# Splitting the delta and w round trip through DRAM into halves, with a new channel order and a few moved schedule pieces

A Trainium2 kernel in raw Bass, reviewed for correctness before it was run.

## The reference

~~~python
import numpy as np
import jax
import jax.numpy as jnp
def _softmax(x, axis=-1):
    return jax.nn.softmax(x, axis=axis)
def _gelu(x):
    return jax.nn.gelu(x, approximate=True)
def _silu(x):
    return jax.nn.silu(x)
def _sigmoid(x):
    return jax.nn.sigmoid(x)
def _layernorm(x, axis=-1, eps=1e-05):
    m = jnp.mean(x, axis=axis, keepdims=True)
    v = jnp.var(x, axis=axis, keepdims=True)
    return (x - m) / jnp.sqrt(v + eps)
def _scatter_add(tgt, idx, src, axis=0):
    return tgt.at[idx].add(src)
def _segment_sum(src, seg, n):
    return jax.ops.segment_sum(src, seg, n)
kernel_name = 'mk_decoder_postln_d1_seqx_r4_25ef60'
def setup_inputs(seed: int=0):
    np.random.seed(seed)
    _w = jnp.asarray
    def _rec_inputs():
        import jax
        import jax.numpy as jnp
        _rk = jax.random.key(seed)
        x = -0.0002928 + 1 * jax.random.normal(jax.random.fold_in(_rk, 1), (32, 256, 256), jnp.float32)
        _lenS = 256 - jax.random.randint(jax.random.fold_in(_rk, 7), (32,), 0, max(1, 256 // 4) + 1, jnp.int32)
        _lenS2 = 256 - jax.random.randint(jax.random.fold_in(_rk, 8), (32,), 0, max(1, 256 // 4) + 1, jnp.int32)
        _ctx_1024P = jax.random.normal(jax.random.fold_in(_rk, 11), (32, 16, 256), jnp.float32)
        _ctx_1024c = jax.random.dirichlet(jax.random.fold_in(_rk, 511), 0.3 * jnp.ones((16,), jnp.float32), (32, 256))
        _ctx_1024t = jnp.einsum('bsk,bkd->bsd', _ctx_1024c, _ctx_1024P)
        _ctx_1024t = _ctx_1024t * jax.lax.rsqrt(jnp.mean(jnp.square(_ctx_1024t)) + 1e-12) * 0.953939
        ctx_1024 = -1.39393e-06 + 0.999914 * (_ctx_1024t + 0.3 * jax.random.normal(jax.random.fold_in(_rk, 611), (32, 256, 256), jnp.float32))
        return (x, ctx_1024)
    x, ctx_1024 = _rec_inputs()
    def _L0_attn_setup():
        import jax, jax.numpy as jnp
        import numpy as np
        CHUNK = 64
        key = jax.random.key(seed)
        ks = jax.random.split(key, 8)
        d_model, d_inner, n_state, dt_rank, k = (256, 512, 16, 64, 3)
        B, L = (2, 256)
        s = 0.02
        return {'x': jax.random.normal(ks[0], (B, L, d_model), jnp.float32), 'W_in': jax.random.normal(ks[1], (2 * d_inner, d_model), jnp.float32) * s, 'b_in': jnp.zeros((2 * d_inner,), jnp.float32), 'conv_w': jax.random.normal(ks[2], (d_inner, 1, k), jnp.float32) * s, 'conv_b': jnp.zeros((d_inner,), jnp.float32), 'W_x': jax.random.normal(ks[3], (dt_rank + 2 * n_state, d_inner), jnp.float32) * s, 'W_dt': jax.random.normal(ks[4], (d_inner, dt_rank), jnp.float32) * s, 'b_dt': jnp.zeros((d_inner,), jnp.float32), 'A_log': jax.random.normal(ks[5], (d_inner, n_state), jnp.float32), 'W_out': jax.random.normal(ks[6], (d_model, d_inner), jnp.float32) * s, 'b_out': jnp.zeros((d_model,), jnp.float32)}
    _L0_attn_all = _L0_attn_setup()
    _L0_attn_in = {k: v for k, v in _L0_attn_all.items() if k in ('W_in', 'b_in', 'conv_w', 'conv_b', 'W_x', 'W_dt', 'b_dt', 'A_log', 'W_out', 'b_out')}
    del _L0_attn_all
    def _L0_xattn_setup():
        import jax, jax.numpy as jnp
        import numpy as np
        D_MODEL = 256
        N_HEADS = 16
        D_K = D_MODEL // N_HEADS
        key = jax.random.key(seed)
        ks = jax.random.split(key, 11)
        B, S = (2, 512)
        scale = 1.0 / np.sqrt(D_MODEL)
        return {'query': jax.random.normal(ks[0], (B, S, D_MODEL), jnp.float32), 'key': jax.random.normal(ks[1], (B, S, D_MODEL), jnp.float32), 'value': jax.random.normal(ks[2], (B, S, D_MODEL), jnp.float32), 'w_q': jax.random.normal(ks[3], (D_MODEL, D_MODEL), jnp.float32) * scale, 'b_q': jnp.zeros((D_MODEL,), jnp.float32), 'w_k': jax.random.normal(ks[4], (D_MODEL, D_MODEL), jnp.float32) * scale, 'b_k': jnp.zeros((D_MODEL,), jnp.float32), 'w_v': jax.random.normal(ks[5], (D_MODEL, D_MODEL), jnp.float32) * scale, 'b_v': jnp.zeros((D_MODEL,), jnp.float32), 'w_o': jax.random.normal(ks[6], (D_MODEL, D_MODEL), jnp.float32) * scale, 'b_o': jnp.zeros((D_MODEL,), jnp.float32)}
    _L0_xattn_all = _L0_xattn_setup()
    _L0_xattn_in = {k: v for k, v in _L0_xattn_all.items() if k in ('w_q', 'b_q', 'w_k', 'b_k', 'w_v', 'b_v', 'w_o', 'b_o')}
    del _L0_xattn_all
    def _L0_ffn_setup():
        import jax, jax.numpy as jnp
        import numpy as np
        D_MODEL = 256
        D_FF = 704
        N_EXPERTS = 8
        key = jax.random.key(seed)
        k_in, k1, k2, k3 = jax.random.split(key, 4)
        scale = 0.02
        inputs = jax.random.normal(k_in, (4, N_EXPERTS * 512, D_MODEL), dtype=jnp.float32)
        w1 = jax.random.normal(k1, (N_EXPERTS, D_MODEL, D_FF), dtype=jnp.float32) * scale
        w3 = jax.random.normal(k3, (N_EXPERTS, D_MODEL, D_FF), dtype=jnp.float32) * scale
        w2 = jax.random.normal(k2, (N_EXPERTS, D_FF, D_MODEL), dtype=jnp.float32) * scale
        return {'inputs': inputs, 'w1': w1, 'w3': w3, 'w2': w2}
    _L0_ffn_all = _L0_ffn_setup()
    _L0_ffn_in = {k: v for k, v in _L0_ffn_all.items() if k in ('w1', 'w3', 'w2')}
    del _L0_ffn_all
    return {'x': x, 'ctx_1024': ctx_1024, 'L0_attn_W_in': _L0_attn_in['W_in'], 'L0_attn_b_in': _L0_attn_in['b_in'], 'L0_attn_conv_w': _L0_attn_in['conv_w'], 'L0_attn_conv_b': _L0_attn_in['conv_b'], 'L0_attn_W_x': _L0_attn_in['W_x'], 'L0_attn_W_dt': _L0_attn_in['W_dt'], 'L0_attn_b_dt': _L0_attn_in['b_dt'], 'L0_attn_A_log': _L0_attn_in['A_log'], 'L0_attn_W_out': _L0_attn_in['W_out'], 'L0_attn_b_out': _L0_attn_in['b_out'], 'L0_xattn_w_q': _L0_xattn_in['w_q'], 'L0_xattn_b_q': _L0_xattn_in['b_q'], 'L0_xattn_w_k': _L0_xattn_in['w_k'], 'L0_xattn_b_k': _L0_xattn_in['b_k'], 'L0_xattn_w_v': _L0_xattn_in['w_v'], 'L0_xattn_b_v': _L0_xattn_in['b_v'], 'L0_xattn_w_o': _L0_xattn_in['w_o'], 'L0_xattn_b_o': _L0_xattn_in['b_o'], 'L0_ffn_w1': _L0_ffn_in['w1'], 'L0_ffn_w3': _L0_ffn_in['w3'], 'L0_ffn_w2': _L0_ffn_in['w2']}
def reference(x, ctx_1024, L0_attn_W_in, L0_attn_b_in, L0_attn_conv_w, L0_attn_conv_b, L0_attn_W_x, L0_attn_W_dt, L0_attn_b_dt, L0_attn_A_log, L0_attn_W_out, L0_attn_b_out, L0_xattn_w_q, L0_xattn_b_q, L0_xattn_w_k, L0_xattn_b_k, L0_xattn_w_v, L0_xattn_b_v, L0_xattn_w_o, L0_xattn_b_o, L0_ffn_w1, L0_ffn_w3, L0_ffn_w2):
    import jax
    import jax.numpy as jnp
    def _L0_attn_ref(x, W_in, b_in, conv_w, conv_b, W_x, W_dt, b_dt, A_log, W_out, b_out):
        import jax, jax.numpy as jnp
        import numpy as np
        CHUNK = 64
        Bsz, L, _ = x.shape
        d_inner, n_state = A_log.shape
        dt_rank = W_dt.shape[1]
        k = conv_w.shape[-1]
        xr = x @ W_in.T + b_in
        xc, res = jnp.split(xr, 2, axis=-1)
        h = jnp.transpose(xc, (0, 2, 1))
        h = jax.lax.conv_general_dilated(h, conv_w, window_strides=(1,), padding=[(k - 1, 0)], dimension_numbers=('NCH', 'OIH', 'NCH'), feature_group_count=d_inner)
        h = h + conv_b[None, :, None]
        u = jax.nn.silu(jnp.transpose(h, (0, 2, 1)))
        xp = u @ W_x.T
        dlt, Bm, Cm = jnp.split(xp, [dt_rank, dt_rank + n_state], axis=-1)
        delta = jax.nn.softplus(dlt @ W_dt.T + b_dt)
        A = -jnp.exp(A_log)
        dA = jnp.exp(jnp.einsum('bld,dn->bldn', delta, A))
        dBu = jnp.einsum('bld,bln,bld->bldn', delta, Bm, u)
        nc = L // CHUNK
        dA_c = dA.reshape(Bsz, nc, CHUNK, d_inner, n_state).transpose(2, 0, 1, 3, 4)
        dBu_c = dBu.reshape(Bsz, nc, CHUNK, d_inner, n_state).transpose(2, 0, 1, 3, 4)
        C_c = Cm.reshape(Bsz, nc, CHUNK, n_state).transpose(2, 0, 1, 3)
        def step(carry, inp):
            a, bu, c = inp
            carry = a * carry + bu
            y = jnp.einsum('bkdn,bkn->bkd', carry, c)
            return (carry, y)
        init = jnp.zeros((Bsz, nc, d_inner, n_state), x.dtype)
        _, ys = jax.lax.scan(step, init, (dA_c, dBu_c, C_c))
        y = ys.transpose(1, 2, 0, 3).reshape(Bsz, L, d_inner)
        y = y * jax.nn.silu(res)
        return y @ W_out.T + b_out
    def _L0_xattn_ref(query, key, value, w_q, b_q, w_k, b_k, w_v, b_v, w_o, b_o):
        import jax, jax.numpy as jnp
        import numpy as np
        D_MODEL = 256
        N_HEADS = 16
        D_K = D_MODEL // N_HEADS
        B, S, _ = query.shape
        def proj(x, w, b):
            y = jnp.einsum('bsd,ed->bse', x, w) + b
            return y.reshape(B, -1, N_HEADS, D_K).transpose(0, 2, 1, 3)
        q = proj(query, w_q, b_q)
        k = proj(key, w_k, b_k)
        v = proj(value, w_v, b_v)
        scores = jnp.einsum('bhqd,bhkd->bhqk', q, k) / np.sqrt(D_K)
        attn = jax.nn.softmax(scores, axis=-1)
        out = jnp.einsum('bhqk,bhkd->bhqd', attn, v)
        out = out.transpose(0, 2, 1, 3).reshape(B, S, D_MODEL)
        out = jnp.einsum('bsd,ed->bse', out, w_o) + b_o
        return out
    def _L0_ffn_ref(inputs, w1, w3, w2):
        import jax, jax.numpy as jnp
        import numpy as np
        D_MODEL = 256
        D_FF = 704
        N_EXPERTS = 8
        B, T, D = inputs.shape
        E = w1.shape[0]
        C = T // E
        x = inputs.reshape(B, E, C, D)
        gate = jnp.einsum('becd,edf->becf', x, w1)
        up = jnp.einsum('becd,edf->becf', x, w3)
        h = jax.nn.silu(gate) * up
        out = jnp.einsum('becf,efd->becd', h, w2)
        return out.reshape(B, T, D)
    x = _layernorm(x + _L0_attn_ref(x, L0_attn_W_in, L0_attn_b_in, L0_attn_conv_w, L0_attn_conv_b, L0_attn_W_x, L0_attn_W_dt, L0_attn_b_dt, L0_attn_A_log, L0_attn_W_out, L0_attn_b_out), axis=-1)
    x = _layernorm(x + _L0_xattn_ref(x, ctx_1024, ctx_1024, L0_xattn_w_q, L0_xattn_b_q, L0_xattn_w_k, L0_xattn_b_k, L0_xattn_w_v, L0_xattn_b_v, L0_xattn_w_o, L0_xattn_b_o), axis=-1)
    x = _layernorm(x + _L0_ffn_ref(x, L0_ffn_w1, L0_ffn_w3, L0_ffn_w2), axis=-1)
    return x
_drawn_inputs = setup_inputs
def setup_inputs(seed=0):
    import zlib
    import numpy as np
    out = dict(_drawn_inputs(seed))
    spreads = {'L0_attn_b_in': (0.0, 0.8),
     'L0_attn_conv_b': (0.0, 0.8),
     'L0_attn_b_dt': (0.0, 0.8),
     'L0_attn_b_out': (0.0, 0.1),
     'L0_xattn_b_q': (0.0, 0.405),
     'L0_xattn_b_k': (0.0, 0.8),
     'L0_xattn_b_v': (0.0, 0.1),
     'L0_xattn_b_o': (0.0, 0.1)}
    factors = {'L0_attn_W_in': 8.0,
     'L0_attn_conv_w': 8.0,
     'L0_attn_W_x': 8.0,
     'L0_attn_W_dt': 8.0,
     'L0_attn_A_log': 8.0,
     'L0_attn_W_out': 8.0}
    for name, (base, spread) in spreads.items():
        noise = np.random.default_rng([zlib.crc32(name.encode()), seed]).standard_normal(out[name].shape)
        drawn = base * np.exp(spread * noise) if base else spread * noise
        out[name] = jnp.asarray(drawn.astype(out[name].dtype))
    for name, factor in factors.items():
        out[name] = (out[name] * factor).astype(out[name].dtype)
    return out
~~~

## The kernel before

This version passed the check below.

Parts that the change does not touch are left out, as marked.

~~~python
import math
from contextlib import ExitStack
import numpy as np
import concourse.bass as bass
from concourse import mybir
F32 = mybir.dt.float32
F32R = mybir.dt.float32r
ALU = mybir.AluOpType
ACT = mybir.ActivationFunctionType
AX = mybir.AxisListType
P = 128
B, L, D = 32, 256, 256
DI, NS, RANK, TAPS = 512, 16, 64, 3
CH = 64
NCH = L // CH
ND = DI // P
KD = D // P
TT = L // P
H, DK = 16, 16
HG = 4
NG = H // HG
SK = 96
E, FF = 8, 704
FT = (FF + P - 1) // P
FL = FF - (FT - 1) * P
FU = FF + 2 * FL
EC = L // E
ET = B * EC
EJ = ET // P
ND_PS = 4
EPS = 1e-5
CUT = 1e20
CT = 32
NU = DI // CT
QS = 4
NDA = 3
NB = 3
NH = 7
RP = 4
HC_DVE = [(1, 0), (1, 1), (3, 1), (4, 1), (5, 0), (5, 1), (6, 1), (8, 0), (9, 1), (10, 0), (10, 1), (12, 1), (14, 1)]
HC_POOL = [t for t in range(NU) if (t, 0) not in HC_DVE or (t, 1) not in HC_DVE]
NPROB = 5
NX = 4
BC = 2 * P
ARENA = (NH + NB + 4 + RP) * QS * L
EXP_LN = "natural_log_exp_and_others"
SLOTS = 16
O_CONV = 1
O_GATE = 2
O_SILU = 9
O_XP = 9
O_DT = 10
O_SP = 10
O_REP = 13
O_SCAN = 17
O_OUT = 36
O_N1 = 40
O_K = 31
O_X1T = 40
O_Q = 43
O_V = 44
O_LD = 48
O_S = 48
O_MT = 52
O_E = 57
O_PV = 61
O_ON = 63
O_ONT = 78
O_OF = 80
O_N2 = 82
O_X2T = 94
LATE_S = (B - 2) * H + 2
LATE_ST = (B - 2) * H - 6
# ... lines 74 to 97 left out
def run_steps(pieces, count):
    deep = max(o for o, _ in pieces) // SLOTS
    by_slot = [[(o // SLOTS, f) for o, f in pieces if o % SLOTS == s] for s in range(SLOTS)]
    for t in range(count + deep):
        for slot in by_slot:
            for steps_back, piece in slot:
                if 0 <= t - steps_back < count:
                    piece(Batch(t - steps_back))
def of_batch(dram, b):
    return dram[b.c]
class Shared:
    def __init__(self, nc, ctx, io, x2_dram, x2T_dram):
        self.io, self.x2_dram, self.x2T_dram = io, x2_dram, x2T_dram
        self.ident = ctx.enter_context(nc.sbuf_tensor("ident", [P, P], F32))
        self.arena = ctx.enter_context(nc.sbuf_tensor("arena", [P, ARENA], F32))
# ... lines 113 to 116 left out
        self.x, self.xT, self.w13_in, self.w2_in = ([ctx.enter_context(nc.semaphore(f"{n}_loaded_{i}")) for i in range(2)]
                                           for n in ("x2", "x2T", "w13", "w2"))
        self.x2_st = [ctx.enter_context(nc.semaphore(f"x2_stored_{i}")) for i in range(2)]
        self.x2T_st = ctx.enter_context(nc.semaphore("x2T_stored"))
        self.last = ctx.enter_context(nc.semaphore("last_columns_ready"))
# ... lines 122 to 127 left out
    def load_columns(self, sp, e, first, last):
        src = self.x2T_dram.rearrange("k e p t -> e p k t")[bass.ds(e, 1), :, :, first:last]
        sp.dma_start(self.x2T[:, e % 2, :, first:last],
                     src.rearrange("a p k t -> (a p) k t")).then_inc(self.xT[e % 2], 16)
    def load_w13(self, sp, e):
        e_at, full = bass.ds(e, 1), (FT - 1) * P
        for name, col, first, last in (("w1", 0, 0, FF), ("w3", FF, full, FF), ("w1", FF + FL, full, FF),
                                       ("w3", FU, 0, full)):
            src = self.io[name].rearrange("e (k p) f -> e p k f", p=P)[e_at].rearrange("a p k f -> (a p) k f")
            sp.dma_start(self.w13[:, e % 2, :, col:col + last - first],
                         src[:, :, first:last]).then_inc(self.w13_in[e % 2], 16)
    def load_w2(self, sp, e):
        e_at, full = bass.ds(e, 1), (FT - 1) * P
        src = self.io["w2"][e_at, 0:full].rearrange("a (k p) d -> (a p) k d", p=P)
        sp.dma_start(self.w2[:, e % 2, 0:FT - 1], src).then_inc(self.w2_in[e % 2], 16)
        src = self.io["w2"][e_at, full:FF].rearrange("a p d -> (a p) d")
        for first in (0, FL):
            sp.dma_start(self.w2[first:first + FL, e % 2, FT - 1], src).then_inc(self.w2_in[e % 2], 16)
def mixers(nc, io, x2_dram, scratch, shared):
    q_dram, k_dram, m_dram, d_dram, w_dram, bc_dram = scratch
    with ExitStack() as ctx:
        def sb(name, shape, dt=F32):
            return ctx.enter_context(nc.sbuf_tensor(name, shape, dt))
        def sem(name):
            return ctx.enter_context(nc.semaphore(name))
# ... lines 153 to 196 left out
        def bank(name, shape):
            return ctx.enter_context(nc.psum_tensor(name, shape, F32))
# ... lines 199 to 215 left out
        s_const_a = sem("const_set_act")
        s_xT, s_ctxT, s_xtok = sem("xT_loaded"), sem("ctxT_loaded"), sem("x_tok_loaded")
        s_conv_mm, s_conv = sem("conv_done"), sem("conv_evacuated")
        s_gate_mm, s_gate = sem("gate_done"), sem("gate_evacuated")
        s_gsilu, s_u = sem("gate_silu_done"), sem("u_ready")
        s_xp_mm, s_xp = sem("x_proj_done"), sem("x_proj_evacuated")
        s_bc_st = sem("bc_in_dram")
        s_bc = [sem(f"bc_replicated_{i}") for i in range(2)]
        s_dt_mm, s_delta, s_w = sem("dt_proj_done"), sem("delta_ready"), sem("w_ready")
        s_cut, s_d_st, s_w_st = sem("delta_cut_at_chunks"), sem("delta_in_dram"), sem("w_in_dram")
        s_rep = [sem(f"delta_w_replicated_{i}") for i in range(NU // 4)]
        s_dA, s_dBu = sem("dA_ready"), sem("dBu_ready")
        s_scan = [sem(f"half_{i}_scanned") for i in range(2)]
        s_hC, s_hC_v = sem("hC_done_pool"), sem("hC_done_dve")
        s_sum = sem("states_summed")
        s_g = sem("gated")
        s_out_mm = sem("out_proj_done")
        s_r1, s_st1, s_mv1, s_ln1 = sem("residual1"), sem("stats1"), sem("moments1"), sem("ln1_steps")
        s_x1 = sem("x1_ready")
# ... lines 235 to 240 left out
        s_s_mm, s_max = sem("scores_done"), sem("max_done")
        s_mT_mm, s_m_hi, s_m_lo = sem("max_transposed"), sem("max_high"), sem("max_low")
        s_m_dram, s_m_row = sem("max_in_dram"), sem("max_rows_loaded")
        s_st_mm, s_exp = sem("scoresT_done"), sem("probs_ready")
# ... lines 245 to 261 left out
        N_WEIGHTS = len(weights)
        N_ROWS = 3
        N_CONV = 5 + TAPS * KD
        N_SET = N_CONV + 2
        STACK_DMAS = 9
# ... lines 267 to 269 left out
        def _(sp):
# ... lines 271 to 281 left out
            def load_x(b):
                src = of_batch(io["xT"], b)
                wait_all(sp, (s_conv_mm, ND, b.back(1), ND), (s_gate_mm, ND, b.back(1), ND))
                sp.dma_start(xT[:, :, TAPS - 1:], src).then_inc(s_xT, 16)
                if not b.back(1):
                    load_weights()
            def bc_load(b):
                wait_all(sp, (s_bc_st, 16, b, 16), (s_hC, len(HC_POOL), b.back(2), len(HC_POOL)),
                         (s_hC_v, len(HC_DVE), b.back(2), len(HC_DVE)))
                rows = bc_dram[b.par].rearrange("(j a q) t -> j (a q t)", j=4, a=2)
                for j in range(4):
                    dst = bc_r[CT * j:CT * (j + 1), b.par].rearrange("p a q t -> p (a q t)")
                    sp.dma_start(dst, rows[j].partition_broadcast(CT)).then_inc(s_bc[b.par], 16)
            def delta_store(b):
                wait_all(sp, (s_cut, 1, b, 1), *[(s, 128, b.back(2), 128) for s in s_rep])
                sp.dma_start(d_dram[b.par], delta[:].rearrange("p k t -> p (k t)")).then_inc(s_d_st, 16)
            def w_store(b):
                wait_all(sp, (s_w, 1, b, 1), *[(s, 128, b.back(2), 128) for s in s_rep])
                sp.dma_start(w_dram[b.par], u[:].rearrange("p k t -> p (k t)")).then_inc(s_w_st, 16)
            def replicate(part):
                def piece(b):
                    n = b.value(NU // RP, part)
                    cols = slice(RP * L * part, RP * L * (part + 1))
                    wait_all(sp, (s_d_st, 16, b, 16), (s_w_st, 16, b, 16))
                    if n >= 2:
                        sp.wait_ge(s_dA, 2 * RP * (n - 1))
                        sp.wait_ge(s_dBu, RP * (n - 1))
                    for tile, dram in ((delta_r, d_dram), (w_r, w_dram)):
                        src = dram[b.par].rearrange("(i s) c -> i (s c)", s=4)[:, cols]
                        for j in range(4):
                            dst = tile[CT * j:CT * (j + 1), n % 2].rearrange("p g t -> p (g t)")
                            sp.dma_start(dst, src).then_inc(s_rep[part], 16)
                return piece
            def load_x_tok(b):
                src = of_batch(io["x_tok"], b)
                wait_all(sp, (s_x2_st[b.par], 8 * X2_DMAS, b.back(NX), 8 * X2_DMAS * (2 - b.par)), (s_x2T_mm, 1, b.back(NX), 1))
                sp.dma_start(xt[:, b.c % NX], src).then_inc(s_xtok, 16)
            def load_ctx(b):
                src = of_batch(io["ctxT"], b)
                wait_all(sp, (s_k_mm, KD, b.back(1), KD), (s_v_mm, TT, b.back(1), TT))
                sp.dma_start(ctxT[:], src).then_inc(s_ctxT, 16)
            def store_parts(dram, hi, lo, done):
                def piece(b):
                    wait_all(sp, (hi, 1, b, 1), (lo, 1, b, 1),
                             *[(s, STACK_DMAS * 16, b.back(2), STACK_DMAS * 16) for s in s_stack])
                    dst = dram[b.par].rearrange("c (m p) t -> p c m t", p=P)
                    sp.dma_start(dst, parts[:].bitcast(F32)).then_inc(done, 16)
                return piece
            def load_stack(gr):
                def piece(b):
                    heads = slice(HG * gr, HG * gr + HG)
                    wait_all(sp, (s_q_dram, 16, b, 16), (s_k_dram, 16, b, 16),
                             (s_st_mm, H, b.back(1), HG * gr + HG))
                    for row in range(4):
                        rows = slice(DK * row, DK * row + DK)
                        for stack, dram, part in ((q_st, q_dram, row // 2), (k_st, k_dram, row % 2)):
                            src = dram[b.par, part].rearrange("(h i) t -> i h t", i=DK)[:, heads, :]
                            sp.dma_start(stack[rows, heads, :].bitcast(F32), src).then_inc(s_stack[gr], 16)
                    sp.dma_start(q_st[4 * DK:4 * DK + 2, heads, :].bitcast(F32),
                                 k_st[4 * DK + 2:4 * DK + 4, heads, :].bitcast(F32)).then_inc(s_stack[gr], 16)
# ... lines 342 to 357 left out
                if b.c == B - 1:
                    sp.wait_ge(s_x2T_st, 16 * (B - 1))
                    for e in range(2):
                        shared.load_columns(sp, e, ET - P, ET - EC)
            def store_x2T(b):
                dst = shared.x2T_dram.rearrange("k e p t -> p (k e) t")[:, :, EC * b.c:EC * (b.c + 1)]
                wait_all(sp, (s_x2T, 1, b, 1))
                sp.dma_start(dst, x2T[:].rearrange("p k (e t) -> p (k e) t", t=EC)).then_inc(s_x2T_st, 16)
            run_steps([
                (O_K - 2, load_ctx),
                (O_Q + 3, store_parts(q_dram, s_q_hi, s_q_lo, s_q_dram)),
                (O_REP + 13, replicate(3)),
                *[(O_LD + 11 + 6 * e, load_expert(e, shared.load_w13)) for e in range(2)],
                *[(O_LD + 14 + 6 * e, load_expert(e, shared.load_w2)) for e in range(2)],
                (O_LD + 23, load_tokens),
                (O_K + 5, store_parts(k_dram, s_k_hi, s_k_lo, s_k_dram)),
                (O_SP + 2, w_store),
                (O_OUT, load_x_tok),
                (0 + 1, load_x),
                (O_SP + 2, delta_store),
                (O_XP + 2, bc_load),
                (O_REP + 1, replicate(0)),
                (O_REP + 7, replicate(2)),
                *[(O_LD + HG * gr - 2, load_stack(gr)) for gr in range(NG)],
                (O_X2T + 3, load_columns),
                (O_X2T + 3, store_x2T),
                (O_REP + 6, replicate(1)),
            ], B)
            sp.wait_ge(s_q_dram, 16 * B)
            sp.wait_ge(s_k_dram, 16 * B)
            sp.wait_ge(s_m_dram, 16 * B * NG)
            sp.wait_ge(s_d_st, 16 * B)
            sp.wait_ge(s_w_st, 16 * B)
            sp.wait_ge(s_bc_st, 16 * B)
        @block.gpsimd
        def _(pool):
            nc.gpsimd.memset(k_st[4 * DK:SK].bitcast(F32), 0.0).then_inc(s_const_p, 1)
            pool.wait_ge(s_const_p, 1)
            nc.gpsimd.memset(q_st[4 * DK:SK].bitcast(F32), 0.0).then_inc(s_const_p, 1)
            pool.wait_ge(s_const_p, 2)
            nc.gpsimd.memset(v[:], 1.0).then_inc(s_const_p, 1)
            pool.wait_ge(s_const_p, 3)
            nc.gpsimd.memset(k_st[4 * DK:4 * DK + 2].bitcast(F32), 1.0).then_inc(s_const_p, 1)
            pool.wait_ge(s_const_v, N_SET)
            def w_piece(b):
                pool.wait_ge(s_delta, b.value(2, 2))
                pool.wait_ge(s_xp_mm, b.value(1, 1))
                pool.tensor_tensor(u[:], u[:], delta[:], ALU.mult).then_inc(s_w, 1)
                pool.wait_ge(s_w, b.value(1, 1))
                starts = delta[:].rearrange("p k (c t) -> p k c t", t=CH)[:, :, :, 0:1]
                nc.gpsimd.memset(starts, CUT).then_inc(s_cut, 1)
            def dBu_piece(t):
                def piece(b):
                    n = b.value(NU, t)
                    pool.wait_ge(s_rep[t // 4], b.value(128, 128))
                    pool.wait_ge(s_bc[b.par], b.same_parity(64))
                    if n >= NB:
                        pool.wait_ge(s_scan[1], n - NB + 1)
                    pool.tensor_tensor(dBu[:, n % NB], w_r[:, n // RP % 2, t % RP].unsqueeze(1).to_broadcast([P, QS, L]),
                                       bc_r[:, b.par, 0], ALU.mult).then_inc(s_dBu, 1)
                return piece
            def hC_piece(t):
                def piece(b):
                    n = b.value(NU, t)
                    halves = [half for half in range(2) if (t, half) not in HC_DVE]
                    states = slice(2 * halves[0], 2 * halves[-1] + 2)
                    pool.wait_ge(s_scan[halves[-1]], n + 1)
                    pool.tensor_tensor(h[:, n % NH, states], h[:, n % NH, states], bc_r[:, b.par, 1, states],
                                       ALU.mult).then_inc(s_hC, 1)
                return piece
            run_steps([
                *[(O_SCAN + t - 1, dBu_piece(t)) for t in range(NU)],
                (O_SP + 2, w_piece),
                *[(O_SCAN + t + 1, hC_piece(t)) for t in HC_POOL],
            ], B)
        @block.scalar
        def _(act):
            nc.scalar.preload_act_table_set(EXP_LN)
            act.wait_ge(s_bias_ld, 16 * len(bias_parts))
            act.wait_ge(s_const_v, N_ROWS)
            nc.scalar.activation(bias[:], rows, ACT.Copy).then_inc(s_const_a, 1)
            nc.scalar.activation(a_neg[:], a_neg[:], ACT.Exp).then_inc(s_const_a, 1)
            def conv_evac(half):
                def piece(b):
                    act.wait_ge(s_conv_mm, b.value(ND, 2 * half + 2))
                    if b.back(1):
                        act.wait_ge(s_w_st, b.back(1).value(16, 16))
                    nc.scalar.activation(u[:, 2 * half:2 * half + 2], a_ps[:], ACT.Copy).then_inc(s_conv, 1)
                return piece
            def gate_evac(half):
                def piece(b):
                    act.wait_ge(s_gate_mm, b.value(ND, 2 * half + 2))
                    if b.back(2):
                        act.wait_ge(s_g, b.back(2).value(ND, 2 * half + 2))
                    nc.scalar.activation(gate[:, b.par, 2 * half:2 * half + 2], f_ps[:], ACT.Copy).then_inc(s_gate, 1)
                return piece
# ... lines 454 to 473 left out
            def xp_evac(b):
                act.wait_ge(s_xp_mm, b.value(1, 1))
                if b.back(1):
                    act.wait_ge(s_dt_mm, b.back(1).value(ND, ND))
                    act.wait_ge(s_bc_st, b.back(1).value(16, 16))
                nc.scalar.activation(xp[0:RANK + 2 * NS], a_ps[0:RANK + 2 * NS, 0, :], ACT.Copy).then_inc(s_xp, 1)
            def softplus(b):
                if not b.back(1):
                    act.wait_ge(s_const_v, N_SET)
                    act.wait_ge(s_const_p, 4)
                if b.back(1):
                    act.wait_ge(s_w, b.back(1).value(1, 1))
                    act.wait_ge(s_d_st, b.back(1).value(16, 16))
                for half, ps in enumerate((a_ps, f_ps)):
                    act.wait_ge(s_dt_mm, b.value(ND, 2 * half + 2))
                    nc.scalar.activation(delta[:, 2 * half:2 * half + 2], ps[:], ACT.Softplus).then_inc(s_delta, 1)
                nc.scalar.preload_act_table_set(EXP_LN)
            def decay(t, half):
                def piece(b):
                    n = b.value(2 * NU, 2 * t + half)
                    act.wait_ge(s_rep[t // 4], b.value(128, 128))
                    if n >= NDA:
                        b_was, rest = divmod(n - NDA, 2 * NU)
                        was = divmod(rest, 2)
                        if was in HC_DVE:
                            act.wait_ge(s_hC_v, len(HC_DVE) * b_was + HC_DVE.index(was) + 1)
                        else:
                            act.wait_ge(s_scan[was[1]], NU * b_was + was[0] + 1)
                    for q in range(2):
                        last = nc.scalar.activation(
                            dA[n % NDA][:, q], delta_r[:, n // (2 * RP) % 2, t % RP], ACT.Exp, scale=a_neg[:, t, 2 * half + q:2 * half + q + 1])
                    last.then_inc(s_dA, 1)
                return piece
# ... lines 507 to 571 left out
            def x2T_evac(b):
# ... lines 573 to 579 left out
                nc.scalar.activation(x2T[:], a_ps[:], ACT.Copy).then_inc(s_x2T, 1)
            def max_high(gr):
                def piece(b):
                    act.wait_ge(s_mT_mm, b.value(NG, gr + 1))
# ... lines 584 to 600 left out
                def piece(b):
                    act.wait_ge(s_m_dram, b.value(NG * 16, 16 * gr + 16))
                    act.wait_ge(s_s_mm, b.value(H, HG * gr + HG))
                    dst = q_st[4 * DK:4 * DK + 2, HG * gr:HG * gr + HG, :].rearrange("p h t -> p (h t)")
                    act.dma_start(dst.bitcast(F32), m_dram[gr]).then_inc(s_m_row, 16)
                return piece
            run_steps([
                (O_SP + 1, softplus),
                (O_V + 1, v_evac),
                (O_SILU, silu),
                *[(O_GATE + 4 * half + 2, later_gate_evac(half)) for half in range(2)],
                (O_SP + 2, first_gate),
                (O_K + 1, high(s_k_mm, s_k_hi, s_q_dram, 1)),
                (O_N2 + 3, store_x2),
                *[(O_SCAN + t - 1, decay(t, 0)) for t in range(NU)],
                *[(O_MT + HG * gr + 2, max_store(gr)) for gr in range(NG)],
                *[(O_MT + HG * gr + 3, max_load(gr)) for gr in range(NG)],
                (O_XP + 1, xp_evac),
                *[(O_MT + HG * gr + 1, max_high(gr)) for gr in range(NG)],
                (O_N2, norm(1, s_mv2, s_ln2, s_x2)),
                *[(O_CONV + 4 * half + 3, conv_evac(half)) for half in range(2)],
                (O_ONT - 1, onT_evac),
                *[(O_PV + HG * gr + 1, oT_evac(gr)) for gr in range(NG)],
                (O_XP + 1, bc_store),
                (O_Q + 1, high(s_q_mm, s_q_hi, s_k_dram, 0)),
                *[(O_SCAN + t - 1, decay(t, 1)) for t in range(NU)],
                *[(O_E + hd, softmax_exp(hd)) for hd in range(H)],
                (O_X1T, x1T_evac),
                (O_X2T, x2T_evac),
                (O_N1 - 3, norm(0, s_mv1, s_ln1, s_x1)),
            ], B)
        @block.vector
        def _(dve):
            nc.vector.memset(xT[:, :, 0:TAPS - 1], 0.0).then_inc(s_const_v, 1)
            nc.vector.memset(eps, EPS).then_inc(s_const_v, 1)
            dve.wait_ge(s_bias_ld, 16 * len(bias_parts))
            nc.vector.tensor_tensor(rows, rows, row_scales, ALU.mult).then_inc(s_const_v, 1)
            dve.wait_ge(s_conv_ld, 32)
            for tap in range(TAPS):
                for k in range(KD):
                    nc.vector.tensor_tensor(w_conv[:, tap, k], w_xc[:, 2 * k:2 * k + 2].rearrange("p q t -> p (q t)"),
                                            conv_rows[:, tap * DI:(tap + 1) * DI], ALU.mult).then_inc(s_const_v, 1)
            dve.wait_ge(s_const_a, 1)
            for first, last, cols in ((0, 96, BC), (96, P, 2 * BC)):
                nc.vector.scalar_tensor_tensor(out=bias[first:last, 0:cols], in0=bias[first:last, 0:cols].bitcast(F32),
                                               scalar=odd[first:last], in1=rows[first:last, 0:cols],
                                               op0=ALU.mult, op1=ALU.add).then_inc(s_const_v, 1)
            nc.vector.memset(xp[RANK + 2 * NS:RANK + 2 * NS + 1], 1.0).then_inc(s_const_v, 1)
            dve.wait_ge(s_const_a, 2)
            nc.vector.tensor_scalar(a_neg[:], a_neg[:], -1.0, None, ALU.mult).then_inc(s_const_v, 1)
            dve.wait_ge(s_const_v, N_SET)
            dve.wait_ge(s_const_p, 4)
            dve.wait_ge(s_const, 16 * N_WEIGHTS)
            def scan(t, half):
                def piece(b):
                    n = b.value(NU, t)
# ... lines 657 to 665 left out
                    nc.vector.tensor_tensor_scan(
                        dst, decays, dBu[:, n % NB, 2 * half:2 * half + 2].rearrange("p q t -> p (q t)"),
                        0.0, ALU.mult, ALU.add).then_inc(s_scan[half], 1)
                return piece
            def hC_piece(t, half):
                def piece(b):
# ... lines 672 to 676 left out
                    nc.vector.tensor_tensor(
                        h[:, n % NH, 2 * half:2 * half + 2], state[:],
                        bc_r[:, b.par, 1, 2 * half:2 * half + 2], ALU.mult).then_inc(s_hC_v, 1)
                return piece
            def gating(m):
                def piece(b):
                    dve.wait_ge(s_sum, b.value(ND, m + 1))
                    dve.wait_ge(s_gsilu, b.value(1, 1))
                    if b.back(1):
                        dve.wait_ge(s_out_mm, b.back(1).value(TT, TT))
                    nc.vector.tensor_tensor(g[:, m], y_ps[:, 0:L], gate[:, b.par, m], ALU.mult).then_inc(s_g, 1)
                return piece
            def residual(i, s_mm, src_ps, s_r, s_st, s_mv, s_steps, s_in, per_batch):
# ... lines 690 to 717 left out
            def max_low(gr):
                def piece(b):
                    dve.wait_ge(s_m_hi, b.value(NG, gr + 1))
                    nc.vector.scalar_tensor_tensor(out=m_rows[:, gr % 2, 1], in0=y_ps[0:HG * TT, L:], scalar=-1.0,
                                                   in1=m_rows[:, gr % 2, 0].bitcast(F32), op0=ALU.mult,
                                                   op1=ALU.subtract).then_inc(s_m_lo, 1)
                return piece
            def head_norm(gr):
                def piece(b):
                    dve.wait_ge(s_on_mm, b.value(NG, gr + 1))
                    src = f_ps[:, 1, :].rearrange("p (a h i) -> p a h i", a=TT, h=HG)
                    if gr:
                        dve.wait_ge(s_on, b.value(NG, gr))
                    else:
                        if b.back(1):
                            dve.wait_ge(s_on, b.back(1).value(NG, NG))
                    nc.vector.reciprocal(rsum[:], src[:, :, :, DK]).then_inc(s_rsum, 1)
                    dve.wait_ge(s_rsum, b.value(NG, gr + 1))
                    if b.back(1):
                        dve.wait_ge(s_onT_mm, b.back(1).value(1, 1))
                    dst = on[:, :, HG * DK * gr:HG * DK * (gr + 1)].rearrange("p a (h i) -> p a h i", i=DK)
                    nc.vector.tensor_tensor(dst, src[:, :, :, 0:DK],
                                            rsum[:].unsqueeze(3).to_broadcast([P, TT, HG, DK]),
                                            ALU.mult).then_inc(s_on, 1)
                return piece
            run_steps([
                *[(O_SCAN + t, scan(t, 0)) for t in range(NU)],
                (O_OF + 1, residual(1, s_of_mm, a_ps, s_r2, s_st2, s_mv2, s_ln2, s_x1, TT)),
                (O_K + 1, low(s_k_hi, s_k_lo)),
                (O_OUT + 1, residual(0, s_out_mm, a_ps, s_r1, s_st1, s_mv1, s_ln1, s_xtok, 16)),
                *[(O_ON + HG * gr + 1, head_norm(gr)) for gr in range(NG)],
                *[(O_SCAN + t, scan(t, 1)) for t in range(NU)],
                *[(O_SCAN + t, hC_piece(t, half)) for t, half in HC_DVE],
                *[(O_S + hd + 1, row_max(hd)) for hd in range(H)],
                *[(O_SCAN + 4 * m + 6, gating(m)) for m in range(ND)],
                (O_Q + 1, low(s_q_hi, s_q_lo)),
                *[(O_MT + HG * gr + 1, max_low(gr)) for gr in range(NG)],
            ], B)
        @block.tensor
        def _(pe):
            pe.wait_ge(s_const_v, N_CONV)
# ... lines 759 to 795 left out
            def x_proj(b):
# ... lines 797 to 801 left out
                for k in range(ND):
                    i = mm(a_ps[0:RANK + 2 * NS, 0, :], w_x[:, k], u[:, k], k == 0, k == ND - 1)
                i.then_inc(s_xp_mm, 1)
                bank_a.read_by(s_xp, 1, b, 1)
            def dt_proj(m):
# ... lines 807 to 893 left out
            def scores(hd):
                def piece(b):
# ... lines 896 to 899 left out
                    if n == LATE_S + 1:
                        pe.wait_ge(s_hC_v, len(HC_DVE) * B)
                        for half in range(2):
                            pe.wait_ge(s_scan[half], NU * B)
                    out = scores_bank(n)
                    for tt in range(TT):
# ... lines 906 to 917 left out
            def scores_T(hd):
                def piece(b):
# ... lines 920 to 923 left out
                    if n == LATE_ST + 1:
                        pe.wait_ge(s_hC_v, len(HC_DVE) * B)
                        for half in range(2):
                            pe.wait_ge(s_scan[half], NU * B)
                    out = scores_T_bank(n)
                    for kt in range(TT):
# ... lines 930 to 989 left out
def experts(nc, out, shared):
    with ExitStack() as ctx:
        def sb(name, shape, dt=F32):
            return ctx.enter_context(nc.sbuf_tensor(name, shape, dt))
        def sem(name):
            return ctx.enter_context(nc.semaphore(name))
        HALF = ET // 2
# ... lines 997 to 1003 left out
        def bank(name):
            return ctx.enter_context(nc.psum_tensor(name, [P, HALF], F32))
# ... lines 1006 to 1014 left out
        OUTS = P // EC
# ... lines 1016 to 1071 left out
        def _(dve):
            nc.vector.memset(eps[:], EPS).then_inc(f_const_v, 1)
            def product(i):
                def piece(b):
# ... lines 1076 to 1083 left out
                    nc.vector.tensor_tensor(hT[first:last, i // 2, HALF * (i % 2):HALF * (i % 2 + 1)],
                                            silu[first:last, i % 2], ups[first:last], ALU.mult).then_inc(f_h, 1)
                return piece
            def shifts(b):
                dve.wait_ge(f_act, b.value(2, 2))
                nc.vector.scalar_tensor_tensor(out=shift[:], in0=tmp[:, 2], scalar=-0.5, in1=rstd[:],
                                               op0=ALU.mult, op1=ALU.mult).then_inc(f_shift, 1)
            def normalise(t):
                def piece(b):
                    dve.wait_ge(f_shift, b.value(1, 1))
                    nc.vector.tensor_scalar(x2[:, b.par, t], x2[:, b.par, t], rstd[:, t:t + 1], shift[:, t:t + 1],
                                            ALU.mult, ALU.add).then_inc(f_n, 1)
                return piece
            def residuals(b):
# ... lines 1098 to 1105 left out
            def moments(b):
# ... lines 1107 to 1112 left out
                nc.vector.scalar_tensor_tensor(out=tmp[:, 3], in0=tmp[:, 0], scalar=float(D) / 4, in1=tmp[:, 0],
                                               op0=ALU.mult, op1=ALU.mult).then_inc(f_ln, 1)
                dve.wait_ge(f_ln, b.value(5, 4))
                nc.vector.tensor_tensor(tmp[:, 4], tmp[:, 1], tmp[:, 3], ALU.add).then_inc(f_ln, 1)
# ... lines 1117 to 1127 left out
        def _(pe):
# ... lines 1129 to 1149 left out
            def down(t):
                def piece(b):
                    pe.wait_ge(f_w2[b.par], b.same_parity(48))
                    pe.wait_ge(f_h, b.value(2 * FT, 2 * FT - 2))
                    for i in range(2):
# ... lines 1155 to 1157 left out
                        else:
                            if b.back(1):
                                pe.wait_ge(f_r, b.back(1).value(EJ, EJ + n - ND_PS + 1))
                        tokens = slice(HALF * i + t * P, HALF * i + (t + 1) * P)
                        for k in range(FT - 1):
                            nc.tensor.matmul(d_ps[(2 * t + i) % ND_PS][:, 0:D], hT[:, k, tokens], w2[:, b.par, k],
                                             start=(k == 0), stop=False)
                    pe.wait_ge(f_h, b.value(2 * FT, 2 * FT))
                    for i in range(2):
                        tokens = slice(HALF * i + t * P, HALF * i + (t + 1) * P)
                        rows = slice(FL - FL * i, P - FL * i)
                        nc.tensor.matmul(d_ps[(2 * t + i) % ND_PS][:, 0:D], hT[rows, FT - 1, tokens], w2[rows, b.par, FT - 1],
                                         start=False, stop=True).then_inc(f_d_mm, 1)
# ... lines 1171 to 1173 left out
                (SLOTS + 3, down(0)),
                *[(SLOTS + 4 + t, down(t)) for t in range(1, EJ // 2)],
            ], E)
def decoder_layer(nc, io, out):
    x2_dram = nc.dram_tensor("x2_rows", (E * ET, D), F32, kind="Internal").ap()
    x2T_dram = nc.dram_tensor("x2_columns", (KD, E, P, ET), F32, kind="Internal").ap()
    q_dram = nc.dram_tensor("q_parts_dram", (2, 2, D, L), F32, kind="Internal").ap()
    k_dram = nc.dram_tensor("k_parts_dram", (2, 2, D, L), F32, kind="Internal").ap()
    m_dram = nc.dram_tensor("max_rows_dram", (NG, 2, HG * L), F32, kind="Internal").ap()
    d_dram = nc.dram_tensor("delta_dram", (2, P, ND * L), F32, kind="Internal").ap()
    w_dram = nc.dram_tensor("w_dram", (2, P, ND * L), F32, kind="Internal").ap()
    bc_dram = nc.dram_tensor("bc_dram", (2, 2 * NS, L), F32, kind="Internal").ap()
    with ExitStack() as ctx:
        shared = Shared(nc, ctx, io, x2_dram, x2T_dram)
        mixers(nc, io, x2_dram, (q_dram, k_dram, m_dram, d_dram, w_dram, bc_dram), shared)
        experts(nc, out, shared)
def layouts(inputs):
    def columns(a, *shape):
        a = np.asarray(a)
        return a.reshape(-1, P, *a.shape[1:]).swapaxes(0, 1).reshape(P, -1, *shape)
    def tokens_last(a):
        return np.asarray(a).transpose(0, 2, 1).reshape(B, KD, P, L).transpose(0, 2, 1, 3)
    i = {k.removeprefix("L0_"): np.asarray(a) for k, a in inputs.items()}
    part, block = np.meshgrid(np.arange(P), np.arange(ND))
    spread = (CT * (4 * (part % 4) + block) + part // 4).reshape(-1)
    tile_part, tile = np.meshgrid(np.arange(P), np.arange(NU), indexing="ij")
    state = QS * (tile_part // CT)[:, :, None] + np.arange(QS)
    xp_rows = np.concatenate([np.arange(RANK)] + [
        RANK + NS * c + QS * j + np.arange(QS) for j in range(NS // QS) for c in range(2)])
    lead = np.arange(L) >= TAPS - 1 - np.arange(TAPS)[:, None]
    conv_w, b_in = i["attn_conv_w"][spread, 0], i["attn_b_in"]
    rows, row_scales = np.zeros((P, 2 * P + 2 * L), np.float32), np.ones((P, 2 * P + 2 * L), np.float32)
    def bias_rows(first, per_block, block_bias):
        for m, a in enumerate(block_bias):
            rows[first + per_block * (m % 2):first + per_block * (m % 2 + 1), P * (m // 2):P * (m // 2 + 1)] = a
        for m in range(2):
            rows[first + per_block * m:first + per_block * (m + 1), 2 * P + L * m:2 * P + L * (m + 1)] = 1.0
    taps = np.concatenate([np.repeat(conv_w.T, 2, axis=0), np.repeat(i["attn_conv_b"][None, spread], 2, axis=0)])
    bias_rows(0, 2 * TAPS + 2, taps.reshape(2 * TAPS + 2, ND, P).swapaxes(0, 1))
    for m in range(ND):
        first = (2 * TAPS + 2) * (m % 2)
        row_scales[first:first + 2 * TAPS, P * (m // 2):P * (m // 2 + 1)] = b_in[spread].reshape(ND, P)[m]
        rows[first:first + 2 * TAPS, 2 * P + L * (m % 2):2 * P + L * (m % 2 + 1)] = np.repeat(lead, 2, axis=0)
    bias_rows(32, 2, b_in[DI:].reshape(ND, 1, P))
    bias_rows(64, 2, np.concatenate([i["xattn_b_q"], i["xattn_b_k"]]).reshape(4, 1, P))
    rows[96:98, 0:D], rows[96:98, D:2 * D], rows[96:98, 2 * D:2 * D + P] = i["attn_b_out"], i["xattn_b_o"], 1.0
    rows[98:100, 0:D], rows[98:100, 2 * D + P:2 * D + 2 * P] = i["xattn_b_v"], 1.0
    return {
# ... lines 1222 to 1237 left out
        "sel": np.tile(np.eye(CT, dtype=np.float32), (P // CT, 1)),
    }
def kernel(**inputs):
# ... lines 1241 to 1244 left out
    io = {k.removeprefix("in_"): nc.dram_tensor(k, a.shape, mybir.dt.from_np(a.dtype), kind="ExternalInput").ap()
          for k, a in arrays.items()}
    out = nc.dram_tensor("out", (B, L, D), F32, kind="ExternalOutput").ap()
# ... lines 1248 to 1251 left out
~~~

## The change

The softplus output `delta` and the product `w = u * delta` go through DRAM so that they can be replicated over four partition groups. Each is now computed, stored and signalled in two halves of two channel blocks, so the first replication can start before the second half is finished. The DRAM tensors become block-major and `spread` is redefined so that each replicated part comes from exactly one block. Some pieces also move within their slots to shorten stalls: `replicate(0)` on SP, `max_high(1)` on ACT and `scan(t, 1)` on DVE.

~~~diff
--- before.py
+++ after.py
@@ -221,9 +221,10 @@
         s_xp_mm, s_xp = sem("x_proj_done"), sem("x_proj_evacuated")
         s_bc_st = sem("bc_in_dram")
         s_bc = [sem(f"bc_replicated_{i}") for i in range(2)]
         s_dt_mm, s_delta, s_w = sem("dt_proj_done"), sem("delta_ready"), sem("w_ready")
-        s_cut, s_d_st, s_w_st = sem("delta_cut_at_chunks"), sem("delta_in_dram"), sem("w_in_dram")
+        s_cut, s_d_st, s_w_st = sem("delta_cut_at_chunks"), *(
+            [sem(f"{n}_half_{i}_in_dram") for i in range(2)] for n in ("delta", "w"))
         s_rep = [sem(f"delta_w_replicated_{i}") for i in range(NU // 4)]
         s_dA, s_dBu = sem("dA_ready"), sem("dBu_ready")
         s_scan = [sem(f"half_{i}_scanned") for i in range(2)]
         s_hC, s_hC_v = sem("hC_done_pool"), sem("hC_done_dve")
@@ -291,24 +292,26 @@
                 rows = bc_dram[b.par].rearrange("(j a q) t -> j (a q t)", j=4, a=2)
                 for j in range(4):
                     dst = bc_r[CT * j:CT * (j + 1), b.par].rearrange("p a q t -> p (a q t)")
                     sp.dma_start(dst, rows[j].partition_broadcast(CT)).then_inc(s_bc[b.par], 16)
-            def delta_store(b):
-                wait_all(sp, (s_cut, 1, b, 1), *[(s, 128, b.back(2), 128) for s in s_rep])
-                sp.dma_start(d_dram[b.par], delta[:].rearrange("p k t -> p (k t)")).then_inc(s_d_st, 16)
-            def w_store(b):
-                wait_all(sp, (s_w, 1, b, 1), *[(s, 128, b.back(2), 128) for s in s_rep])
-                sp.dma_start(w_dram[b.par], u[:].rearrange("p k t -> p (k t)")).then_inc(s_w_st, 16)
+            def store_half(half):
+                def piece(b):
+                    blocks = slice(2 * half, 2 * half + 2)
+                    wait_all(sp, (s_w, 2, b, half + 1), *[(s, 128, b.back(2), 128) for s in s_rep])
+                    sp.dma_start(w_dram[b.par, blocks].rearrange("k p t -> p k t"), u[:, blocks]).then_inc(s_w_st[half], 16)
+                    wait_all(sp, (s_cut, 2, b, half + 1))
+                    sp.dma_start(d_dram[b.par, blocks].rearrange("k p t -> p k t"),
+                                 delta[:, blocks]).then_inc(s_d_st[half], 16)
+                return piece
             def replicate(part):
                 def piece(b):
                     n = b.value(NU // RP, part)
-                    cols = slice(RP * L * part, RP * L * (part + 1))
-                    wait_all(sp, (s_d_st, 16, b, 16), (s_w_st, 16, b, 16))
+                    wait_all(sp, (s_d_st[part // 2], 16, b, 16), (s_w_st[part // 2], 16, b, 16))
                     if n >= 2:
                         sp.wait_ge(s_dA, 2 * RP * (n - 1))
                         sp.wait_ge(s_dBu, RP * (n - 1))
                     for tile, dram in ((delta_r, d_dram), (w_r, w_dram)):
-                        src = dram[b.par].rearrange("(i s) c -> i (s c)", s=4)[:, cols]
+                        src = dram[b.par, part].rearrange("(i s) t -> i (s t)", s=4)
                         for j in range(4):
                             dst = tile[CT * j:CT * (j + 1), n % 2].rearrange("p g t -> p (g t)")
                             sp.dma_start(dst, src).then_inc(s_rep[part], 16)
                 return piece
@@ -363,21 +366,20 @@
                 dst = shared.x2T_dram.rearrange("k e p t -> p (k e) t")[:, :, EC * b.c:EC * (b.c + 1)]
                 wait_all(sp, (s_x2T, 1, b, 1))
                 sp.dma_start(dst, x2T[:].rearrange("p k (e t) -> p (k e) t", t=EC)).then_inc(s_x2T_st, 16)
             run_steps([
+                (O_REP + 1, replicate(0)),
                 (O_K - 2, load_ctx),
                 (O_Q + 3, store_parts(q_dram, s_q_hi, s_q_lo, s_q_dram)),
                 (O_REP + 13, replicate(3)),
                 *[(O_LD + 11 + 6 * e, load_expert(e, shared.load_w13)) for e in range(2)],
                 *[(O_LD + 14 + 6 * e, load_expert(e, shared.load_w2)) for e in range(2)],
                 (O_LD + 23, load_tokens),
                 (O_K + 5, store_parts(k_dram, s_k_hi, s_k_lo, s_k_dram)),
-                (O_SP + 2, w_store),
                 (O_OUT, load_x_tok),
                 (0 + 1, load_x),
-                (O_SP + 2, delta_store),
+                *[(O_SP + 2, store_half(half)) for half in range(2)],
                 (O_XP + 2, bc_load),
-                (O_REP + 1, replicate(0)),
                 (O_REP + 7, replicate(2)),
                 *[(O_LD + HG * gr - 2, load_stack(gr)) for gr in range(NG)],
                 (O_X2T + 3, load_columns),
                 (O_X2T + 3, store_x2T),
@@ -385,10 +387,11 @@
             ], B)
             sp.wait_ge(s_q_dram, 16 * B)
             sp.wait_ge(s_k_dram, 16 * B)
             sp.wait_ge(s_m_dram, 16 * B * NG)
-            sp.wait_ge(s_d_st, 16 * B)
-            sp.wait_ge(s_w_st, 16 * B)
+            for half in range(2):
+                sp.wait_ge(s_d_st[half], 16 * B)
+                sp.wait_ge(s_w_st[half], 16 * B)
             sp.wait_ge(s_bc_st, 16 * B)
         @block.gpsimd
         def _(pool):
             nc.gpsimd.memset(k_st[4 * DK:SK].bitcast(F32), 0.0).then_inc(s_const_p, 1)
@@ -398,15 +401,18 @@
             nc.gpsimd.memset(v[:], 1.0).then_inc(s_const_p, 1)
             pool.wait_ge(s_const_p, 3)
             nc.gpsimd.memset(k_st[4 * DK:4 * DK + 2].bitcast(F32), 1.0).then_inc(s_const_p, 1)
             pool.wait_ge(s_const_v, N_SET)
-            def w_piece(b):
-                pool.wait_ge(s_delta, b.value(2, 2))
-                pool.wait_ge(s_xp_mm, b.value(1, 1))
-                pool.tensor_tensor(u[:], u[:], delta[:], ALU.mult).then_inc(s_w, 1)
-                pool.wait_ge(s_w, b.value(1, 1))
-                starts = delta[:].rearrange("p k (c t) -> p k c t", t=CH)[:, :, :, 0:1]
-                nc.gpsimd.memset(starts, CUT).then_inc(s_cut, 1)
+            def w_piece(half):
+                def piece(b):
+                    blocks = slice(2 * half, 2 * half + 2)
+                    pool.wait_ge(s_delta, b.value(2, half + 1))
+                    pool.wait_ge(s_xp_mm, b.value(1, 1))
+                    pool.tensor_tensor(u[:, blocks], u[:, blocks], delta[:, blocks], ALU.mult).then_inc(s_w, 1)
+                    pool.wait_ge(s_w, b.value(2, half + 1))
+                    starts = delta[:, blocks].rearrange("p k (c t) -> p k c t", t=CH)[:, :, :, 0:1]
+                    nc.gpsimd.memset(starts, CUT).then_inc(s_cut, 1)
+                return piece
             def dBu_piece(t):
                 def piece(b):
                     n = b.value(NU, t)
                     pool.wait_ge(s_rep[t // 4], b.value(128, 128))
@@ -426,9 +432,9 @@
                                        ALU.mult).then_inc(s_hC, 1)
                 return piece
             run_steps([
                 *[(O_SCAN + t - 1, dBu_piece(t)) for t in range(NU)],
-                (O_SP + 2, w_piece),
+                *[(O_SP + 2, w_piece(half)) for half in range(2)],
                 *[(O_SCAN + t + 1, hC_piece(t)) for t in HC_POOL],
             ], B)
         @block.scalar
         def _(act):
@@ -440,9 +446,9 @@
             def conv_evac(half):
                 def piece(b):
                     act.wait_ge(s_conv_mm, b.value(ND, 2 * half + 2))
                     if b.back(1):
-                        act.wait_ge(s_w_st, b.back(1).value(16, 16))
+                        act.wait_ge(s_w_st[half], b.back(1).value(16, 16))
                     nc.scalar.activation(u[:, 2 * half:2 * half + 2], a_ps[:], ACT.Copy).then_inc(s_conv, 1)
                 return piece
             def gate_evac(half):
                 def piece(b):
@@ -481,10 +487,11 @@
                 if not b.back(1):
                     act.wait_ge(s_const_v, N_SET)
                     act.wait_ge(s_const_p, 4)
                 if b.back(1):
-                    act.wait_ge(s_w, b.back(1).value(1, 1))
-                    act.wait_ge(s_d_st, b.back(1).value(16, 16))
+                    act.wait_ge(s_w, b.back(1).value(2, 2))
+                    for half in range(2):
+                        act.wait_ge(s_d_st[half], b.back(1).value(16, 16))
                 for half, ps in enumerate((a_ps, f_ps)):
                     act.wait_ge(s_dt_mm, b.value(ND, 2 * half + 2))
                     nc.scalar.activation(delta[:, 2 * half:2 * half + 2], ps[:], ACT.Softplus).then_inc(s_delta, 1)
                 nc.scalar.preload_act_table_set(EXP_LN)
@@ -606,8 +613,9 @@
                 return piece
             run_steps([
                 (O_SP + 1, softplus),
                 (O_V + 1, v_evac),
+                (O_MT + HG + 1, max_high(1)),
                 (O_SILU, silu),
                 *[(O_GATE + 4 * half + 2, later_gate_evac(half)) for half in range(2)],
                 (O_SP + 2, first_gate),
                 (O_K + 1, high(s_k_mm, s_k_hi, s_q_dram, 1)),
@@ -615,9 +623,9 @@
                 *[(O_SCAN + t - 1, decay(t, 0)) for t in range(NU)],
                 *[(O_MT + HG * gr + 2, max_store(gr)) for gr in range(NG)],
                 *[(O_MT + HG * gr + 3, max_load(gr)) for gr in range(NG)],
                 (O_XP + 1, xp_evac),
-                *[(O_MT + HG * gr + 1, max_high(gr)) for gr in range(NG)],
+                *[(O_MT + HG * gr + 1, max_high(gr)) for gr in range(NG) if gr != 1],
                 (O_N2, norm(1, s_mv2, s_ln2, s_x2)),
                 *[(O_CONV + 4 * half + 3, conv_evac(half)) for half in range(2)],
                 (O_ONT - 1, onT_evac),
                 *[(O_PV + HG * gr + 1, oT_evac(gr)) for gr in range(NG)],
@@ -743,11 +751,11 @@
             run_steps([
                 *[(O_SCAN + t, scan(t, 0)) for t in range(NU)],
                 (O_OF + 1, residual(1, s_of_mm, a_ps, s_r2, s_st2, s_mv2, s_ln2, s_x1, TT)),
                 (O_K + 1, low(s_k_hi, s_k_lo)),
+                *[(O_SCAN + t, scan(t, 1)) for t in range(NU)],
                 (O_OUT + 1, residual(0, s_out_mm, a_ps, s_r1, s_st1, s_mv1, s_ln1, s_xtok, 16)),
                 *[(O_ON + HG * gr + 1, head_norm(gr)) for gr in range(NG)],
-                *[(O_SCAN + t, scan(t, 1)) for t in range(NU)],
                 *[(O_SCAN + t, hC_piece(t, half)) for t, half in HC_DVE],
                 *[(O_S + hd + 1, row_max(hd)) for hd in range(H)],
                 *[(O_SCAN + 4 * m + 6, gating(m)) for m in range(ND)],
                 (O_Q + 1, low(s_q_hi, s_q_lo)),
@@ -1179,10 +1187,10 @@
     x2T_dram = nc.dram_tensor("x2_columns", (KD, E, P, ET), F32, kind="Internal").ap()
     q_dram = nc.dram_tensor("q_parts_dram", (2, 2, D, L), F32, kind="Internal").ap()
     k_dram = nc.dram_tensor("k_parts_dram", (2, 2, D, L), F32, kind="Internal").ap()
     m_dram = nc.dram_tensor("max_rows_dram", (NG, 2, HG * L), F32, kind="Internal").ap()
-    d_dram = nc.dram_tensor("delta_dram", (2, P, ND * L), F32, kind="Internal").ap()
-    w_dram = nc.dram_tensor("w_dram", (2, P, ND * L), F32, kind="Internal").ap()
+    d_dram = nc.dram_tensor("delta_dram", (2, ND, P, L), F32, kind="Internal").ap()
+    w_dram = nc.dram_tensor("w_dram", (2, ND, P, L), F32, kind="Internal").ap()
     bc_dram = nc.dram_tensor("bc_dram", (2, 2 * NS, L), F32, kind="Internal").ap()
     with ExitStack() as ctx:
         shared = Shared(nc, ctx, io, x2_dram, x2T_dram)
         mixers(nc, io, x2_dram, (q_dram, k_dram, m_dram, d_dram, w_dram, bc_dram), shared)
@@ -1194,9 +1202,9 @@
     def tokens_last(a):
         return np.asarray(a).transpose(0, 2, 1).reshape(B, KD, P, L).transpose(0, 2, 1, 3)
     i = {k.removeprefix("L0_"): np.asarray(a) for k, a in inputs.items()}
     part, block = np.meshgrid(np.arange(P), np.arange(ND))
-    spread = (CT * (4 * (part % 4) + block) + part // 4).reshape(-1)
+    spread = (CT * (4 * block + part % 4) + part // 4).reshape(-1)
     tile_part, tile = np.meshgrid(np.arange(P), np.arange(NU), indexing="ij")
     state = QS * (tile_part // CT)[:, :, None] + np.arange(QS)
     xp_rows = np.concatenate([np.arange(RANK)] + [
         RANK + NS * c + QS * j + np.arange(QS) for j in range(NS // QS) for c in range(2)])
~~~

## The check

The check is the build for the chip, then a run in the instruction-level simulator with its race detector on. The run must end, and the outputs must be finite and agree with the reference within bounds. The ways it can end:

A. it passes
B. a data race: two accesses to the same memory (SBUF, PSUM or DRAM) that nothing orders, a PSUM bank conflict among them
C. a semaphore race: a wait that different increments can meet, or an increment or clear that is not ordered with a wait and can change what the wait sees
D. deadlock or hang: instructions wait on each other for ever, whether the build finds the cycle, the simulator stops, or the run times out
E. NaN or inf turns up in an output or on the way
F. wrong values: finite, but they differ from the reference by more than the check allows
G. a read of memory that was never written or still holds another tile's data, or an access out of bounds
H. the build refuses the kernel: no space, an operand or instruction that the hardware rules do not allow, or a check of the builder such as low-precision accumulation
I. the chip stops the program with an error

## The review, before the run

**Channel order (largest semantic change).** The old replication gave unit `4*part + k` the data at partition `4i + part`, block `k`. The new `dram[b.par, part].rearrange("(i s) t -> i (s t)", s=4)` gives unit `4*part + s`, row `i`, the data at partition `4i + s`, block `part`.
- New `spread` at that place is `32*(4*part + s) + i`, which is `32*unit + i`, as before.
- It is still a bijection: `4*block + p%4` covers 0..15 and `p//4` covers 0..31.
- `a_neg`, `sel`, `gate` and `b_in[DI:]` use unit order or natural order, so they need no change.
- The visible conv weights, conv bias and `b_in` go through `spread`. The hidden `W_x` and `W_dt` layouts should as well.
- `x_proj` sums channels in another grouping, which only changes rounding.

**Shapes.** The store writes `[P, 2, L]` from `delta[:, blocks]` to `"k p t -> p k t"`. The replicate source is `[32, 1024]` and its destination is `[32, 4*256]`. Both match. Part `p` reads block `p`, which lies in half `p // 2`, and that is the semaphore it waits on.

**Counts.**
- `s_delta`: two per batch. `w_piece(half)` waits for `2c + half + 1`.
- `s_w`, `s_cut`: now two per batch. The stores wait for `2c + half + 1`, and `softplus` waits for `value(2, 2)` of the previous batch.
- `s_d_st[half]`, `s_w_st[half]`: 16 per batch each. Replication, `conv_evac`, `softplus` and the final waits all use 16 per batch.
- `s_rep[part]`: still 8 DMAs, 128 per batch.
- All replications of batch c precede the stores of c+1 in SP order (slots 14, 3, 4, 10, then 12), so later increments cannot meet their waits.

**Reuse of `u`.** `conv_evac(half)` writes exactly the blocks covered by `s_w_st[half]`. The Pool product waited on `s_xp_mm`, so PE's reads are ordered through Pool, the store and the semaphore.

**Reuse of `delta`.** `softplus` waits on both `s_d_st` halves. Each follows `s_cut`, so the `CUT` memset is covered. While ACT writes half 1, Pool touches only half 0. The memset waits for its product with `pool.wait_ge(s_w, b.value(2, half + 1))`, the same-engine wait that the Trainium skill's GPSIMD Engine Reference requires when different cores are involved.

**Reuse of DRAM parity slots.** The first wait in `store_half` takes all four `s_rep` at batch c-2. The second store follows it in program order.

**SP move.** `replicate(0)` now precedes the q store, `load_w2` and `load_stack(0)` in slot 14. It needs the slot-12 stores plus `s_dA >= 32c - 8` and `s_dBu >= 16c - 4`. Those are unit 11 of the previous batch, issued in slot 11. None of them needs that q store. `store_parts` still precedes `load_stack(0)`.

**ACT move.** `max_high(1)` has offset 57, slot 9, and now precedes `silu`. It needs the group's transpose in slot 8, which needs `row_max(7)` in slot 8. The DVE work ahead of that needs decays of unit 7, from ACT slot 7. No return path to slot-9 `silu` or `decay(9, 0)` was found. Group order stays 0, 1, 2, 3, so the `s_m_hi` counts hold.

**DVE move.** `scan(t, 1)` precedes `residual(0)` (slot 5) and `head_norm` (slots 0, 4, 8, 12). Its decay comes from the previous ACT slot. In slot 4 that decay sits behind `conv_evac(0)`, which needs the slot-1 and slot-3 convolutions, not `residual(0)`. Half 0 still precedes half 1, so Pool's use of `s_scan[1]` for both halves holds, and `hC_piece` still follows both scans.

**Build.** The starred generator unpacks to two lists, and the names are unique. Two extra semaphores are a small addition. A stale use of `s_d_st` or `s_w_st` in hidden code would pass a list to a wait and fail at once. A stale `s_w` wait would be too weak, but every buffer it guards has its wait in view.

**Least trust.** The moved ACT and DVE pieces deserve it, because they drop program-order edges on which hidden PSUM bank bookkeeping might have leaned. Visible handovers use explicit semaphores (`s_on`, `s_m_hi`, `s_hC_v`).

A 87%, B 4%, C 1%, D 3%, E 0.5%, F 2.5%, G 0.5%, H 1%, I 0.5%.

Forecast: A

## The result

The version passed the check. It also gave the right result on a Trainium2 chip.

## Why

The version passed, so the layout, the counts and the buffer reuse all had to hold together. The visible code shows how each does, apart from the weight layouts in the omitted lines.

**Layout.** The channel order and the DRAM order had to change as a pair.
- Before, part `p` took partition `4i + p` and all four blocks. The old `spread` put channel `32*(4p + k) + i` there.
- Now `dram[b.par, part].rearrange("(i s) t -> i (s t)", s=4)` takes block `p` and partitions `4i + s`. The new `spread`, `CT * (4 * block + part % 4) + part // 4`, puts `32*(4p + s) + i` there.
- Unit `4p + s` still holds its own 32 channels, so `a_neg[:, t]` and `delta_r[..., t % RP]` agree as before.
- With the old `spread` kept, unit `4p + s` would have carried the channels of unit `4s + p`. The values would be finite and wrong (not run).

**Which half a replication waits for.** Part `p` reads block `p`, and blocks 0-1 and 2-3 are stored separately. The wait is on `s_d_st[part // 2]` and `s_w_st[part // 2]`, 16 per batch.
- Had every part waited on half 0's semaphores alone, part 2 would have had no wait on the semaphores of block 2's own store (not run).
- With one semaphore shared by both halves, a wait for half 0 alone would be unsafe, because increments of one half could fill the count of the other. The Trainium skill's DMA page asks for one semaphore per in-flight slot for this reason.
- Within one semaphore, SP waits for batch c in `replicate` before it issues the stores of batch c+1. Those replications stand in slots 14, 3, 4 and 10, and the next stores in slot 12.

**Pool counts.** `s_w` and `s_cut` now rise by two per batch. `store_half` waits with `(s_w, 2, b, half + 1)` and `(s_cut, 2, b, half + 1)`, and `softplus` with `b.back(1).value(2, 2)`. Had the old `(1, 1)` form stayed in the store, batch c would wait for c+1, while the first half needs 2c+1. The first half's store could then run before its product from batch 1 on, and the second half's, which needs 2c+2, already in batch 0 (not run).

**Reuse of `u` and `delta`.** `conv_evac(half)` overwrites blocks `2*half` and `2*half + 1`, which are exactly those that `s_w_st[half]` covers. `softplus` waits for both `s_d_st` halves before it writes. Each of those stores follows `s_cut`, so the `CUT` memset is also finished. Inside Pool, `pool.wait_ge(s_w, b.value(2, half + 1))` keeps the memset behind the product that still reads `delta`.

**Reuse of the DRAM slots.** The first wait in `store_half` includes every `s_rep` for batch c-2. The `delta` store follows it on the same queue, so it needs no second copy of that wait.

**Moved pieces.** `replicate(0)` for batch c needs `s_dA >= 32c - 8` and `s_dBu >= 16c - 4`. Both are met by unit 11 of the previous batch, which Pool and ACT issue in slot 11, before SP's slot 14. `max_high` keeps its group order, with slots 5, 9, 13 and then 1 of the next step. In each slot `scan(t, 0)` still comes before `scan(t, 1)`, and `hC_piece` after both.

The evidence does not settle how the omitted TensorE and ACT lines use the shared PSUM banks around the moved pieces. It shows that no race or hang was found and that the outputs agreed. Nothing shown says whether the version is faster.

## On a chip

The GPSIMD Engine Reference in the Trainium skill says that consecutive Pool instructions do not synchronise the eight cores. The run on a Trainium2 chip gave the right result, which speaks for that run and not for every timing.

## The review in hindsight

The review forecast A and was right. The step that decided it was working out both channel orders in full, "New `spread` at that place is `32*(4*part + s) + i`, which is `32*unit + i`, as before", followed by the check that half `p // 2` is the one each part waits on. The counts of `s_w`, `s_cut`, `s_d_st` and `s_w_st` were done with numbers and match the code.

One small flaw concerns the Pool wait. The review rests it on a rule for different cores, but product and memset cover the same partitions, so each core meets only its own data there. The wait orders the overwrite after the read in any case, and the conclusion stands.

The moved ACT and DVE pieces were named as least certain. That was fair, since the bank handovers around them stand partly in omitted lines.

## What to carry to other kernels

When a transfer is split into halves, recheck four things: the count per trip at every wait, which half each reader needs, which half each overwrite must wait for, and whether each half has its own semaphore. The last matters because increments of two transfers in flight can together meet a wait meant for one. When a DRAM layout changes along with a channel permutation, compose the two maps for one general element before and after, and compare the results.
